# A change to a kernel

A Trainium2 kernel in raw Bass. Each change is traced through the code before it is run; then its result is given, and at the end why.

## The inputs

From the reference program:

~~~python
kernel_name = 'mk_flamingo_gated_d2_seqx_r8_0ed603'
~~~

The reference program's inputs, by name, type and shape:

~~~text
x: float32 [32, 64, 128]
ctx_1024: float32 [32, 64, 128]
mask_Bx1xS2_ik1: int32 [32, 1, 64]
g_xattn: float32 [2]
g_ffn: float32 [2]
L0_ffn_U1: float32 [128, 32]
L0_ffn_V1: float32 [32, 512]
L0_ffn_b1: float32 [512]
L0_ffn_U2: float32 [512, 32]
L0_ffn_V2: float32 [32, 128]
L0_ffn_b2: float32 [128]
L1_xattn_Wq: float32 [128, 128]
L1_xattn_bq: float32 [128]
L1_xattn_Wk: float32 [128, 128]
L1_xattn_bk: float32 [128]
L1_xattn_Wv: float32 [128, 128]
L1_xattn_bv: float32 [128]
L1_xattn_Wo: float32 [128, 128]
L1_xattn_bo: float32 [128]
L1_ffn_in_proj_w: float32 [384, 128]
L1_ffn_in_proj_b: float32 [384]
L1_ffn_out_proj_w: float32 [128, 128]
L1_ffn_out_proj_b: float32 [128]
L1_ffn_ln1_g: float32 [128]
L1_ffn_ln1_b: float32 [128]
L1_ffn_ln2_g: float32 [128]
L1_ffn_ln2_b: float32 [128]
L1_ffn_wg: float32 [128, 8]
L1_ffn_w1: float32 [8, 128, 512]
L1_ffn_b1: float32 [8, 512]
L1_ffn_w2: float32 [8, 512, 128]
L1_ffn_b2: float32 [8, 128]
~~~

## The kernel

This version passes the check below. Parts that the changes do not touch are left out, as marked.

~~~python
from contextlib import ExitStack
import concourse.bass as bass
from concourse import mybir
F32 = mybir.dt.float32
BF16 = mybir.dt.bfloat16
I32 = mybir.dt.int32
I16 = mybir.dt.int16
ALU = mybir.AluOpType
ACT = mybir.ActivationFunctionType
AX_X = mybir.AxisListType.X
P = 128
D = 128
NB, NS = 32, 64
T = NB * NS // P
G = 4
TG = T // G
GT = TG * P
KEYS = 64
R = 32
FC = 4
H0 = 16
HD0 = D // H0
H1, HD1 = 4, 32
L, N = 32, 64
E = 8
CAP = NB * NS // E
EPS = 1e-5
SCALE_A = 1.0 / 16.0 ** 0.5
KEEP_A = 1.0 / (1.0 - 0.1 / (128 * 256))
SCALE_C = float(HD0) ** -0.5
SCALE_D = float(HD1) ** -0.5
MASKED = -1e30
A, B, C, SA, LN1, LN2 = range(6)
BQ, BK, BV, IPB, L1G, L1B, FB1 = 0, 1, 2, 3, 6, 7, 8
NCOLS = FB1 + FC
J_KT0, J_VT0, J_KT1, J_VT1, J_KT2, J_VT2, J_KT3, J_VT3 = range(8)
J_KT = (J_KT0, J_KT1, J_KT2, J_KT3)
J_VT = (J_VT0, J_VT1, J_VT2, J_VT3)
J_WC = J_VT3 + 1
J_BACK = J_WC + 4
W1_ORDER = [4, 5, 6, 7, 0, 1, 2, 3]
RING = (6, 7, 0, 1, 2, 3)
JOB_BANK = (5, 4, 7, 4, 7, 5, 7, 5, 5, 4, 5, 4, 7, 7)
def selected_by(g, e, half=1):
    return 2 * (g * (E - 1) + e - 1) + half + 1
def program(nc, x, ctxt, ctx_cols, mask, gates4, ffn_in, ffn_w, b2,
            xattn_w, bo, self_w, cols, ipb, opb, ln1g, ln1b, ln2g, ln2b, wg, w1b, w2, mb2, out):
    with ExitStack() as ctx:
        def sb(name, shape, dt=F32):
            return ctx.enter_context(nc.sbuf_tensor(name, shape, dt))
        def sem(name):
            return ctx.enter_context(nc.semaphore(name))
        def row(v):
            return v.rearrange("(o n) -> o n", o=1)
        def spread(ap, k):
            return ap.unsqueeze(1).to_broadcast([P, k, ap.shape[1]])
        def along(ap, k):
            return ap.unsqueeze(len(ap.shape)).to_broadcast([*ap.shape, k])
        ps = ctx.enter_context(nc.psum_tensor("ps", [P, 8, 512], F32))
        x0, x1, x2, x3 = (sb(f"x{i}", [P, T, D]) for i in range(4))
# ... lines 61 to 66 left out
        stats = sb("stats", [P, T, 6])
        mv = sb("mv", [P, T, 2])
        veps = sb("veps", [P, T])
        rstd = sb("rstd", [P, T])
        mrstd = sb("mrstd", [P, T])
        nmr = sb("nmr", [P, T])
# ... lines 73 to 152 left out
        ident_ready, moe_const = sem("ident_ready"), sem("moe_const")
        prep_filled, prep_taken, k_masked, v_masked, vo_ready, c8_ready, c8_filled = (
            sem(n) for n in ("prep_filled", "prep_taken", "k_masked", "v_masked", "vo_ready", "c8_ready", "c8_filled"))
        gates_ready, bo_ready = sem("gates_ready"), sem("bo_ready")
        mbias_ready = sem("mbias_ready")
        dve_own = sem("dve_own")
        stats_ready, rstd_ready, norm_ready = (
            [sem(f"{n}{s}") for s in range(6)] for n in ("stats_ready", "rstd_ready", "norm_ready"))
        xT_filled, xT_ready = ([sem(f"{n}{s}") for s in range(4)] for n in ("xT_filled", "xT_ready"))
        vo_filled = sem("vo_filled")
        negmax_ready, prob_a, prob_c, shifted, exped, x1_ready, x3_ready = (
            sem(n) for n in ("negmax_ready", "prob_a", "prob_c", "shifted", "exped", "x1_ready", "x3_ready"))
        score_filled, probT_filled, probT_ready, pv_filled = (
            [sem(f"{n}{k}") for k in "ac"] for n in ("score_filled", "probT_filled", "probT_ready", "pv_filled"))
        w1_filled, w1_ready, low_out_filled, low_out_ready = (
            sem(n) for n in ("w1_filled", "w1_ready", "low_out_filled", "low_out_ready"))
        h_filled, h_ready, ffn_filled, xb2_ready = (
            sem(n) for n in ("h_filled", "h_ready", "ffn_filled", "xb2_ready"))
        qc_filled, qc_ready = sem("qc_filled"), sem("qc_ready")
        qd_filled, qd_ready, kd_filled, kd_ready, vd_filled, vd_ready = (
            sem(n) for n in ("qd_filled", "qd_ready", "kd_filled", "kd_ready", "vd_filled", "vd_ready"))
        sd_filled, sd_shifted, sd_exped, pdT_ready, od_filled, od_ready, op_filled, xr_ready = (
            sem(n) for n in ("sd_filled", "sd_shifted", "sd_exped", "pdT_ready", "od_filled", "od_ready",
                             "op_filled", "xr_ready"))
        kblk_zero, vd3_ready, rsd_ready, sd_weighed, kd_half_ready, od_half_ready = (
            sem(n) for n in ("kblk_zero", "vd3_ready", "rsd_ready", "sd_weighed", "kd_half_ready", "od_half_ready"))
        quad_ready, rep_filled, c8blk_ready, gk_ready, gkT_filled, gkT_ready, sum_ready = (
            sem(n) for n in ("quad_ready", "rep_filled", "c8blk_ready", "gk_ready", "gkT_filled", "gkT_ready", "sum_ready"))
        hatT_filled, y1T_ready, lg_filled, lsh_ready, lexp_ready, chosen_ready, count_filled = (
            sem(n) for n in ("hatT_filled", "y1T_ready", "lg_filled", "lsh_ready", "lexp_ready",
                             "chosen_ready", "count_filled"))
        last_res_ready = sem("last_res_ready")
        odd_hat_ready = sem("odd_hat_ready")
        kept_ready, gate_ready, kept0_ready = (sem(n) for n in ("kept_ready", "gate_ready", "kept0_ready"))
        expert_filled, opened, selected, y1b_filled, xf_ready, res_ready = (
            sem(n) for n in ("expert_filled", "opened", "selected", "y1b_filled", "xf_ready", "res_ready"))
        def tiles(g):
            return range(g * TG, (g + 1) * TG)
        def grp(g):
            return slice(g * TG, (g + 1) * TG)
        def head_out(g, h):
            b = 4 - g % 2 * 4
            return ps[HD1 * h:HD1 * h + HD1, b:b + 4, :].rearrange("p k (q r l) -> p k q r l", q=TG, r=H1)[:, :, :, h, :]
        def y1b_bank(g):
            return 5 - g % 2
        def key_cols(batch):
            c = (batch // 8 * TG + batch % 4) * P + batch % 8 // 4 * KEYS
            return slice(c, c + KEYS)
        def slot(t):
            return t // TG * TG + t % 2 * 2 + t % TG // 2
        block = ctx.enter_context(nc.Block())
        @block.sync
        def _(sp):
            ov = out.rearrange("(t b) s d -> (b s) t d", b=2)
            def load_x(g):
                sp.dma_start(x0[:, grp(g), :], x[:, grp(g), :]).then_inc(ld_x[g], 16)
            def load_ctx(g):
                sp.dma_start(ctxv[:, grp(g), :], ctxt[:, grp(g), :]).then_inc(ld_ctx[g], 16)
            def load_ctxT(g):
                sp.dma_start(ctxT[:, g * GT:(g + 1) * GT], ctx_cols[:, g * GT:(g + 1) * GT]).then_inc(ld_ctxT[g], 16)
            load_x(0)
            load_x(1)
            load_ctxT(0)
            sp.dma_start(wT[:, :, :], xattn_w).then_inc(ld_w, 16)
            sp.dma_start(mrow[:, :], mask.rearrange("b o s -> o (b s)")).then_inc(ld_mask, 16)
            load_x(2)
            load_ctxT(1)
            load_x(3)
            load_ctxT(2)
            load_ctxT(3)
            load_ctx(0)
            load_ctx(1)
            load_ctx(2)
            load_ctx(3)
            sp.dma_start(ffi[:, :], ffn_in).then_inc(ld_inner, 16)
            sp.dma_start(ffw[:, :, :], ffn_w).then_inc(ld_ffn, 16)
            sp.dma_start(b2g[:, :], row(b2).to_broadcast([P, D])).then_inc(ld_b2, 16)
            sp.dma_start(bo16[:, :], row(bo).to_broadcast([P, D])).then_inc(ld_bo, 16)
            sp.dma_start(ipT[:, :, :], self_w).then_inc(ld_ip, 16)
            sp.dma_start(w1T[:, :, :, :], w1b).then_inc(ld_w1, 16)
            sp.dma_start(w2s[:, :, :, :], w2).then_inc(ld_w2, 16)
            for dst, v in ((obb, opb), (l1gb, ln1g), (l1bb, ln1b), (l2gb, ln2g), (l2bb, ln2b)):
                sp.dma_start(dst[:, :], row(v).to_broadcast([P, D])).then_inc(ld_bc, 16)
            sp.dma_start(wgs[:, :], wg).then_inc(ld_moe, 16)
            sp.dma_start(mb2s[:, :], mb2).then_inc(ld_moe, 16)
            for g in range(G):
                if g < G - 1:
                    sp.wait_ge(res_ready, g + 1)
                else:
                    sp.wait_ge(last_res_ready, 1)
                sp.dma_start(ov[:, grp(g), :], res[:, grp(g), :]).then_inc(stored, 16)
            sp.wait_ge(stored, 16 * G)
        @block.gpsimd
        def _(pool):
            own = [0]
            def after(ins):
                own[0] += 1
                ins.then_inc(pool_own, 1)
                pool.wait_ge(pool_own, own[0])
            nc.gpsimd.memset(minus_half[:, :], -0.5)
            after(nc.gpsimd.memset(ident[:, :], 0.0))
            nc.gpsimd.affine_select(out=ident[:, :], in_=ident[:, :], compare_op=ALU.not_equal, fill=1.0,
                                    base=0, pattern=[[-1, P]], channel_multiplier=1).then_inc(ident_ready, 1)
            nc.gpsimd.memset(ones[:, :], 1.0).then_inc(ident_ready, 1)
            def rsqrt(s, g):
                pool.wait_ge(stats_ready[s], g + 1)
                nc.gpsimd.tensor_tensor(rstd[:, grp(g)], veps[:, grp(g)], minus_half[:, :],
                                        ALU.pow).then_inc(rstd_ready[s], 1)
            def rsqrt_shift(s, g):
                pool.wait_ge(stats_ready[s], g + 1)
                after(nc.gpsimd.tensor_tensor(rstd[:, grp(g)], veps[:, grp(g)], minus_half[:, :], ALU.pow))
                after(nc.gpsimd.tensor_tensor(mrstd[:, grp(g)], mv[:, grp(g), 0], rstd[:, grp(g)], ALU.mult))
                nc.gpsimd.tensor_scalar(nmr[:, grp(g)], mrstd[:, grp(g)], -1.0, None, ALU.mult).then_inc(rstd_ready[s], 1)
            def mask_heads(buf, jobs, g):
                pool.wait_ge(prep_taken, jobs[g] + 1)
                v = buf[:, g * GT:(g + 1) * GT].rearrange("p (r h) -> p r h", h=H0)
                nc.gpsimd.tensor_tensor(v, v, spread(head_mask[:, :], GT // H0), ALU.mult).then_inc(
                    v_masked if jobs is J_VT else k_masked, 1)
            def add_b2(g):
                pool.wait_ge(x1_ready, g + 1)
                nc.gpsimd.tensor_tensor(xb2[:, grp(g), :], x1[:, grp(g), :], spread(b2g[:, :], TG),
                                        ALU.add).then_inc(xb2_ready, 1)
            def final_base(g):
                pool.wait_ge(norm_ready[SA], g + 1)
                nc.gpsimd.tensor_tensor(xf[:, grp(g), :], x3[:, grp(g), :], spread(l2bb[:, :], TG),
                                        ALU.add).then_inc(xf_ready, 1)
            def zero_keys(c):
                nc.gpsimd.memset(hT[:, c, :], 0.0).then_inc(kblk_zero, 1)
            def self_base(g):
                pool.wait_ge(norm_ready[SA], g + 1)
                nc.gpsimd.tensor_tensor(xr[:, grp(g), :], xn[:, grp(g), :], spread(obb[:, :], TG),
                                        ALU.add).then_inc(xr_ready, 1)
            after(nc.gpsimd.memset(head_mask[:, :], 1.0))
            after(nc.gpsimd.affine_select(out=head_mask[:, :], in_=head_mask[:, :], compare_op=ALU.is_ge, fill=0.0,
                                          base=0, pattern=[[-HD0, H0]], channel_multiplier=1))
            after(nc.gpsimd.affine_select(out=head_mask[:, :], in_=head_mask[:, :], compare_op=ALU.is_ge, fill=0.0,
                                          base=HD0 - 1, pattern=[[HD0, H0]], channel_multiplier=-1))
            rsqrt(A, 0)
            rsqrt(A, 1)
            mask_heads(vmT, J_VT, 0)
            rsqrt(A, 2)
            rsqrt(A, 3)
            pool.wait_ge(gates_ready, 1)
            pool.wait_ge(ld_b2, 16)
            after(nc.gpsimd.tensor_scalar(b2g[:, :], b2g[:, :], gates[:, 2:3], None, ALU.mult))
            mask_heads(vmT, J_VT, 1)
            mask_heads(kmT, J_KT, 0)
            rsqrt(B, 0)
            pool.wait_ge(ld_bo, 16)
            nc.gpsimd.tensor_scalar(bo16[:, :], bo16[:, :], 1.0 / H0, None, ALU.mult).then_inc(bo_ready, 1)
            mask_heads(kmT, J_KT, 1)
            add_b2(0)
            rsqrt(B, 1)
            rsqrt(B, 2)
            rsqrt(B, 3)
            rsqrt(C, 0)
            mask_heads(kmT, J_KT, 2)
            mask_heads(kmT, J_KT, 3)
            add_b2(1)
            add_b2(2)
            add_b2(3)
            rsqrt(C, 1)
            mask_heads(vmT, J_VT, 2)
            rsqrt(C, 2)
            pool.wait_ge(low_out_filled, G)
            zero_keys(0)
            zero_keys(1)
            rsqrt(C, 3)
            pool.wait_ge(ld_bc, 16 * 5)
            nc.gpsimd.tensor_scalar(l2gb[:, :], l2gb[:, :], gates[:, 3:4], None, ALU.mult).then_inc(moe_const, 1)
            after(nc.gpsimd.tensor_scalar(l2bb[:, :], l2bb[:, :], gates[:, 3:4], None, ALU.mult))
            zero_keys(2)
            zero_keys(3)
            mask_heads(vmT, J_VT, 3)
            rsqrt(SA, 0)
            rsqrt(SA, 1)
            rsqrt(SA, 2)
            rsqrt(SA, 3)
            nc.gpsimd.tensor_copy(identb[:, :], ident[:, :]).then_inc(moe_const, 1)
            nc.gpsimd.affine_select(out=tri[:, :], in_=ones[:, :], compare_op=ALU.is_ge, fill=0.0, base=0,
                                    pattern=[[1, P]], channel_multiplier=-1).then_inc(moe_const, 1)
            nc.gpsimd.iota(rank8[:, :], pattern=[[-1, E]], base=E, channel_multiplier=0,
                           allow_small_or_imprecise_dtypes=True).then_inc(moe_const, 1)
            after(nc.gpsimd.memset(rep8[:, :, :], 0.0))
            nc.gpsimd.affine_select(out=rep8[:, :, :], in_=rep8[:, :, :], compare_op=ALU.not_equal, fill=1.0, base=0,
                                    pattern=[[0, T], [-1, E]], channel_multiplier=1).then_inc(moe_const, 1)
            pool.wait_ge(norm_ready[SA], G)
            for g in range(G):
                self_base(g)
            for g in range(G - 1):
                pool.wait_ge(rsd_ready, g + 1)
                nc.gpsimd.tensor_tensor(pd[:, g, :, :], pd[:, g, :, :], along(rsd[:, g, :], L),
                                        ALU.mult).then_inc(sd_weighed, 1)
            pool.wait_ge(pdT_ready, G)
            for g in range(G):
                final_base(g)
            for g in range(G):
                (rsqrt_shift if g < 2 else rsqrt)(LN1, g)
            rsqrt_shift(LN2, 0)
            for g in range(G - 1):
                if g + 1 < G - 1:
                    rsqrt_shift(LN2, g + 1)
                pool.wait_ge(norm_ready[LN2], g + 1)
                after(nc.gpsimd.tensor_tensor(hat[:, grp(g), :], hat[:, grp(g), :], spread(l2gb[:, :], TG), ALU.mult))
                nc.gpsimd.tensor_tensor(res[:, grp(g), :], hat[:, grp(g), :], xf[:, grp(g), :],
                                        ALU.add).then_inc(res_ready, 1)
            rsqrt(LN2, G - 1)
        @block.scalar
        def _(act):
            def take(j, dst, src, **kw):
                act.wait_ge(prep_filled, j + 1)
                fn = ACT.Identity if kw else ACT.Copy
                nc.scalar.activation(dst, src, fn, **kw).then_inc(prep_taken, 1)
            def job(j):
                return ps[:, JOB_BANK[j], :]
            def take_wc(i):
                e = W1_ORDER[2 * i]
                take(J_WC + i, wcT[:, e:e + 2, :], job(J_WC + i)[:, 0:2 * (P + 1)].rearrange("p (e n) -> p e n", e=2))
            def take_back(i):
                e = W1_ORDER[4 * i]
                take(J_BACK + i, wc[:, e:e + 4, :], job(J_BACK + i).rearrange("p (e n) -> p e n", e=4))
            def take_kt(g):
                take(J_KT[g], kmT[:, g * GT:(g + 1) * GT], job(J_KT[g]), bias=col[:, BK:BK + 1], scale=1.0)
            def take_vt(g):
                take(J_VT[g], vmT[:, g * GT:(g + 1) * GT], job(J_VT[g]), bias=col[:, BV:BV + 1], scale=1.0)
            def normalise(s, g, src, dst):
                act.wait_ge(rstd_ready[s], g + 1)
                for t in tiles(g):
                    ins = nc.scalar.activation(dst[:, t, :], src[:, t, :], ACT.Identity,
                                               bias=nmr[:, t:t + 1], scale=rstd[:, t:t + 1])
                ins.then_inc(norm_ready[s], 1)
            def take_xT(s, g):
                act.wait_ge(xT_filled[s], g + 1)
                nc.scalar.activation(xT[:, g * GT:(g + 1) * GT], ps[:, g, :], ACT.Copy).then_inc(xT_ready[s], 1)
            def take_xT_by_n(g):
                act.wait_ge(xT_filled[SA], g + 1)
                nc.scalar.activation(xnl[:, :, 8 * g:8 * g + 8].rearrange("p n l -> p l n"),
                                     ps[:, g, :].rearrange("p (l n) -> p l n", n=N), ACT.Copy).then_inc(xT_ready[SA], 1)
            def take_probT(k, g):
                act.wait_ge(probT_filled[k], g + 1)
                nc.scalar.activation(probT[:, g, :, :], ps[:, g, 0:2 * P].rearrange("p (i q) -> p i q", i=2),
                                     ACT.Copy).then_inc(probT_ready[k], 1)
            def take_inner_weights(b):
                act.wait_ge(w1_filled, 1)
                nc.scalar.activation(w1c[:, :, :], ps[:, b, :].rearrange("p (c n) -> p c n", c=FC),
                                     ACT.Copy).then_inc(w1_ready, 1)
            def take_low_out(g):
                act.wait_ge(low_out_filled, g + 1)
                if g >= 2:
                    act.wait_ge(ffn_filled, g - 1)
                nc.scalar.activation(low_out[g % 2][:, :], ps[:, g, :], ACT.Copy).then_inc(low_out_ready, 1)
            def gelu(g, c):
                act.wait_ge(h_filled, g * FC + c + 1)
                nc.scalar.activation(hT[:, c, g * GT:(g + 1) * GT], ps[:, 4 + c % 2, :], ACT.Gelu_apprx_tanh,
                                     bias=col[:, FB1 + c:FB1 + c + 1], scale=1.0).then_inc(h_ready, 1)
            def exp_a(g):
                act.wait_ge(negmax_ready, g + 1)
                for i in range(TG):
                    q = g * TG + i
                    ins = nc.scalar.activation(prob[:, q, :], ps[:, g, i * KEYS:(i + 1) * KEYS], ACT.Exp,
                                               bias=negmax[:, q:q + 1], scale=SCALE_A, accum_out=ssum[:, q, 0:1])
                ins.then_inc(prob_a, 1)
            def exp_c(g):
                act.wait_ge(shifted, g + 1)
                v = prob[:, grp(g), :]
                nc.scalar.activation(v, v, ACT.Exp, scale=SCALE_C).then_inc(exped, 1)
            def take_qc(g):
                act.wait_ge(qc_filled, g + 1)
                nc.scalar.activation(qcT[:, g * GT:(g + 1) * GT], ps[:, g, :], ACT.Identity,
                                     bias=col[:, BQ:BQ + 1], scale=1.0).then_inc(qc_ready, 1)
            def take_queries(g):
                act.wait_ge(qd_filled, g + 1)
                act.wait_ge(norm_ready[C], G)
                nc.scalar.activation(qdT[:, :, 8 * g:8 * g + 8], ps[:, g, :].rearrange("p (n l) -> p n l", n=N),
                                     ACT.Identity, bias=col[:, IPB:IPB + 1], scale=1.0).then_inc(qd_ready, 1)
            def take_key_blocks(g):
                act.wait_ge(kd_filled, g + 1)
                act.wait_ge(kblk_zero, FC)
                for h in range(H1 if g < 2 else 2):
                    hs = slice(HD1 * h, HD1 * h + HD1)
                    ins = nc.scalar.activation(kblk[hs, :, h, 8 * g:8 * g + 8],
                                               ps[hs, 7, :].rearrange("p (n l) -> p n l", n=N),
                                               ACT.Identity, bias=col[hs, IPB + 1:IPB + 2], scale=1.0)
                ins.then_inc(kd_ready, 1)
            def take_heads(g):
                act.wait_ge(od_filled, g + 1)
                for h in range(H1 if g < 2 else 2):
                    hs = slice(HD1 * h, HD1 * h + HD1)
                    ins = nc.scalar.activation(oT[hs, 16 * g:16 * g + 16, :].rearrange("p (q k) l -> p k q l", k=4),
                                               head_out(g, h), ACT.Identity, bias=col[hs, IPB + 2:IPB + 3], scale=1.0)
                ins.then_inc(od_ready, 1)
            def take_hatT(g):
                act.wait_ge(hatT_filled, g + 1)
                nc.scalar.activation(y1T[:, g * GT:(g + 1) * GT], ps[:, g, :], ACT.Identity,
                                     bias=col[:, L1B:L1B + 1], scale=col[:, L1G:L1G + 1]).then_inc(y1T_ready, 1)
            nc.scalar.dma_start(gates_in[:, :], gates4.rearrange("(o n) -> o n", o=1).to_broadcast([P, 4])).then_inc(ld_gate, 16)
            nc.scalar.dma_start(col[:, :], cols).then_inc(ld_col, 16)
            act.wait_ge(ld_gate, 16)
# ... lines 451 to 554 left out
            def open_sum(g):
                act.wait_ge(expert_filled, g * E + 1)
                act.wait_ge(kept0_ready, 1)
                for t in tiles(g):
                    ins = nc.scalar.activation(acc[:, t, :], ps[:, RING[g * E % len(RING)],
                                                                t % TG * P:(t % TG + 1) * P], ACT.Copy,
                                               scale=kept0[:, t:t + 1])
                ins.then_inc(opened, 1)
# ... lines 563 to 566 left out
            for g in range(G - 1):
                normalise(LN2, g, xr, hat)
                if g + 2 < G:
                    open_sum(g + 2)
        @block.tensor
        def _(pe):
            def mm(o, lhsT, rhs, start=True, stop=True):
                return nc.tensor.matmul(o, lhsT, rhs, start=start, stop=stop)
            def job(j):
                return ps[:, JOB_BANK[j], :]
            def transpose4(dst, src):
                for i in range(4):
                    ins = nc.tensor.transpose(dst[:, i * P:(i + 1) * P], src(i), ident[:, :])
                return ins
            def x_transposes(s, g):
                pe.wait_ge(norm_ready[s], g + 1)
                transpose4(ps[:, g, :], lambda i: xn[:, g * TG + i, :]).then_inc(xT_filled[s], 1)
            def prob_transposes(k, g):
                pe.wait_ge(prob_a if k == 0 else prob_c, g + 1)
                for i in range(2):
                    q = g * TG + 2 * i
                    ins = nc.tensor.transpose(ps[:, g, i * P:(i + 1) * P],
                                              prob[:, q:q + 2, :].rearrange("p t k -> p (t k)"), ident[:, :])
                ins.then_inc(probT_filled[k], 1)
# ... lines 591 to 611 left out
            def wc_half(j, i):
                o = job(J_WC + j)
                pe.wait_ge(ld_w2, 16)
                pe.wait_ge(ld_w1, 16)
                e = W1_ORDER[2 * j + i]
                for c in range(FC):
                    ins = mm(o[:, i * (P + 1):(i + 1) * (P + 1)], w2s[:, e, c, :], w1T[:, e, c, :],
                             start=(c == 0), stop=(c == FC - 1))
                if i == 1:
                    ins.then_inc(prep_filled, 1)
            def back_job(j):
                o = job(J_BACK + j)
                pe.wait_ge(prep_taken, J_WC + 2 * (j + 1))
                transpose4(o, lambda i: wcT[:, W1_ORDER[4 * j + i], 0:P]).then_inc(prep_filled, 1)
            def kt_job(g):
                pe.wait_ge(ld_ctxT[g], 16)
                mm(job(J_KT[g]), wT[:, 0, :], ctxT[:, g * GT:(g + 1) * GT]).then_inc(prep_filled, 1)
            def vt_job(g):
                mm(job(J_VT[g]), wT[:, 1, :], ctxT[:, g * GT:(g + 1) * GT]).then_inc(prep_filled, 1)
# ... lines 631 to 643 left out
            def scores_c(g):
                pe.wait_ge(qc_ready, g + 1)
                pe.wait_ge(k_masked, g + 1)
                for t in tiles(g):
                    for b in range(2):
                        c = slot(t) % TG * KEYS
                        ins = mm(ps[64 * b:64 * b + 64, g, c:c + KEYS],
                                 qcT[:, t * P + 64 * b:t * P + 64 * b + 64], kmT[:, key_cols(2 * t + b)])
                ins.then_inc(score_filled[1], 1)
            def values_out(g):
                pe.wait_ge(v_masked, g + 1)
                for i in range(TG):
                    c = (g * TG + i) * P
                    ins = mm(ps[:, 7, i * P:(i + 1) * P], vmT[:, c:c + P], wT[:, 3, :])
                ins.then_inc(vo_filled, 1)
            def hidden(g, c):
                pe.wait_ge(w1_ready, 1)
                pe.wait_ge(xT_ready[B], g + 1)
                mm(ps[:, 4 + c % 2, :], w1c[:, c, :], xT[:, g * GT:(g + 1) * GT]).then_inc(h_filled, 1)
            def inner_weights(b):
                mm(ps[:, b, :], ffi[:, 0:P], ffi[:, P:P + FC * P]).then_inc(w1_filled, 1)
            def low_out_sums(g):
                pe.wait_ge(h_ready, (g + 1) * FC)
                if g == 0:
                    pe.wait_ge(ld_ffn, 16)
                for c in range(FC):
                    ins = mm(ps[R * c:R * c + R, g, :], u2[:, c, :], hT[:, c, g * GT:(g + 1) * GT])
                ins.then_inc(low_out_filled, 1)
            def ffn_out(g):
                pe.wait_ge(low_out_ready, g + 1)
                for i in range(TG):
                    ins = mm(ps[:, g, i * P:(i + 1) * P], low_out[g % 2][:, i * P:(i + 1) * P], v2)
                ins.then_inc(ffn_filled, 1)
            def query_c(g):
                pe.wait_ge(xT_ready[C], g + 1)
                mm(ps[:, g, :], wT[:, 2, :], xT[:, g * GT:(g + 1) * GT]).then_inc(qc_filled, 1)
            def query_d(g):
                pe.wait_ge(xT_ready[SA], g + 1)
                mm(ps[:, g, :], ipT[:, 0, :], xnl[:, :, 8 * g:8 * g + 8]).then_inc(qd_filled, 1)
            def keys_d(g):
                pe.wait_ge(xT_ready[SA], g + 1)
                mm(ps[:, 7, :], ipT[:, 1, :], xnl[:, :, 8 * g:8 * g + 8]).then_inc(kd_filled, 1)
# ... lines 686 to 828 left out
            def self_values(g):
                for i in range(TG):
                    q = g * TG + i
                    ins = mm(ps[:, 4 + g, i * P:(i + 1) * P], xnl[:, 4 * q:4 * q + 4, :].rearrange("p n l -> p (n l)"),
                             ipT[:, 2, :])
                ins.then_inc(vd_filled, 1)
# ... lines 835 to 838 left out
            def head_scores(g):
                for i in range(TG):
                    for k in range(4):
                        n = 4 * (g * TG + i) + k
                        ins = mm(ps[L * k:L * k + L, g, i * P:(i + 1) * P], qdT[:, n, :],
                                 kblk[:, n, :, :].rearrange("p h m -> p (h m)"))
                ins.then_inc(sd_filled, 1)
# ... lines 846 to 862 left out
            head_scores(1)
            self_values(2)
            self_values(3)
            head_scores(2)
            head_scores(3)
            for g in range(G):
                head_values(g)
            pe.wait_ge(od_ready, G)
            pe.wait_ge(od_half_ready, 2)
            for g in range(G):
                for i in range(TG):
                    t = g * TG + i
                    for b in range(2):
                        ins = mm(ps[64 * b:64 * b + 64, g, i * P:(i + 1) * P], oT[:, :, 2 * t + b], ipT[:, 3, :])
                ins.then_inc(op_filled, 1)
            pe.wait_ge(ld_moe, 16 * 2)
            pe.wait_ge(ld_w2, 16)
            def expert(i):
                g, e = divmod(i, E)
                pe.wait_ge(y1T_ready, G if i == 5 else g + 1)
                before = i - len(RING)
                if before >= 0 and before % E == 0:
                    pe.wait_ge(opened, before // E + 1)
                elif before >= 0:
                    pe.wait_ge(selected, selected_by(*divmod(before, E)))
                for t in range(TG):
                    c = g * GT + t * P
                    ins = mm(ps[:, RING[i % len(RING)], t * P:(t + 1) * P], y1T[:, c:c + P], wc[:, e, :])
                ins.then_inc(expert_filled, 1)
            def logits(g):
                pe.wait_ge(y1T_ready, g + 1)
                for t in tiles(g):
                    ins = mm(ps[:, 4, t * E:(t + 1) * E], y1T[:, t * P:(t + 1) * P], wgs[:, :])
                return ins
            def hat_transposes(g):
                if g < 2:
                    pe.wait_ge(norm_ready[LN1], g + 1)
                else:
                    pe.wait_ge(odd_hat_ready, g - 1)
                transpose4(ps[:, g, :], lambda i: hat[:, g * TG + i, :]).then_inc(hatT_filled, 1)
            hat_transposes(0)
            nc.tensor.transpose(ps[0:E, 5, 0:P], wcT[:, :, P], ident[:, :]).then_inc(c8_filled, 1)
            pe.wait_ge(prep_taken, J_BACK + 2)
            expert(0)
            hat_transposes(1)
            logits(0)
            hat_transposes(2)
            logits(1)
            hat_transposes(3)
            logits(2)
            logits(3).then_inc(lg_filled, 1)
            pe.wait_ge(moe_const, 5)
            pe.wait_ge(c8_ready, 1)
            mm(ps[:, 5, P:2 * P], rep8[:, :, :].rearrange("e t f -> e (t f)"), c8[:, :]).then_inc(rep_filled, 1)
            expert(1)
            pe.wait_ge(chosen_ready, 1)
            mm(ps[:, 4, T * E:2 * T * E], tri[:, :], chosen[:, :, :].rearrange("p t e -> p (t e)"), stop=False)
            for t in range(T - 1):
                ins = mm(ps[:, 4, (T + t + 1) * E:2 * T * E], ones[:, :], spread(chosen[:, t, :], T - 1 - t),
                         start=False, stop=(t == T - 2))
            ins.then_inc(count_filled, 1)
            def y1_rows(g):
                if g == 0:
                    pe.wait_ge(c8blk_ready, 1)
                else:
                    pe.wait_ge(gkT_ready, 1)
                if g > 1:
                    pe.wait_ge(sum_ready, g - 1)
                for i, t in enumerate(tiles(g)):
                    mm(ps[:, y1b_bank(g), i * P:(i + 1) * P], y1T[:, t * P:(t + 1) * P], ident[:, :],
                       start=(i == 0), stop=False)
            def gated_biases(g):
                pe.wait_ge(gkT_ready, 1)
                rows = slice(TG * E * g, TG * E * (g + 1))
                for i in range(TG):
                    ins = mm(ps[:, y1b_bank(g), i * P:(i + 1) * P], gkT[rows, :], c8blk[rows, i, :],
                             start=False, stop=(i == TG - 1))
                ins.then_inc(y1b_filled, 1)
            for i in range(2, G * E):
                expert(i)
                if i == 5:
                    y1_rows(0)
                    pe.wait_ge(gk_ready, 1)
                    nc.tensor.transpose(ps[:, 4, 2 * P:3 * P], gk[:, :, :].rearrange("p t e -> p (t e)"),
                                        ident[:, :]).then_inc(gkT_filled, 1)
                if i == 7:
                    gated_biases(0)
                if i > E and i % E == 3:
                    y1_rows(i // E)
                    gated_biases(i // E)
        @block.vector
        def _(dve):
            own = [0]
            def mark(ins):
                own[0] += 1
                ins.then_inc(dve_own, 1)
            def settle():
                dve.wait_ge(dve_own, own[0])
            def statistics(s, g, src):
                for t in tiles(g):
                    ins = nc.vector.bn_stats(stats[:, t, :], src[:, t, :])
                mark(ins)
                settle()
                for t in tiles(g):
                    ins = nc.vector.bn_aggr(mv[:, t, :], stats[:, t, :])
                mark(ins)
                settle()
                nc.vector.tensor_scalar(veps[:, grp(g)], mv[:, grp(g), 1], EPS, None, ALU.add).then_inc(stats_ready[s], 1)
            def normalise(s, g, src, dst, ready=None):
                dve.wait_ge(rstd_ready[s], g + 1)
                for t in tiles(g):
                    ins = nc.vector.tensor_scalar(dst[:, t, :], src[:, t, :], mv[:, t, 0:1], rstd[:, t:t + 1],
                                                  ALU.subtract, ALU.mult)
                ins.then_inc(ready or norm_ready[s], 1)
            def by_slot(buf, g, half):
                return buf[:, g * TG + 2 * half:g * TG + 2 * half + 2, :]
            def mask_bias(g):
                for b in range(2):
                    m = mrow[:, 2 * g * TG * KEYS:2 * (g + 1) * TG * KEYS].rearrange(
                        "o (i j b k) -> o b j i k", i=2, j=2, b=2)
                    c = (2 * g + b) * TG * KEYS
                    ins = nc.vector.tensor_scalar(
                        mbias[:, c:c + TG * KEYS].rearrange("o (j i k) -> o j i k", j=2, i=2), m[:, b], 0.0, MASKED,
                        ALU.is_equal, ALU.mult)
                ins.then_inc(mbias_ready, 1)
            def take_key_blocks(g):
                dve.wait_ge(kd_filled, g + 1)
                dve.wait_ge(kblk_zero, FC)
                for h in range(2, H1):
                    hs = slice(HD1 * h, HD1 * h + HD1)
                    ins = nc.vector.tensor_scalar(kblk[hs, :, h, 8 * g:8 * g + 8],
                                                  ps[hs, 7, :].rearrange("p (n l) -> p n l", n=N),
                                                  col[hs, IPB + 1:IPB + 2], None, ALU.add)
                ins.then_inc(kd_half_ready, 1)
            def row_maxima(g):
                dve.wait_ge(score_filled[0], g + 1)
                mark(nc.vector.tensor_reduce(mx[:, grp(g), 0], ps[:, g, 0:TG * KEYS].rearrange("p (t k) -> p t k", k=KEYS),
                                             axis=AX_X, op=ALU.max))
                settle()
                nc.vector.tensor_scalar(negmax[:, grp(g)], mx[:, grp(g), 0], -SCALE_A, None,
                                        ALU.mult).then_inc(negmax_ready, 1)
            def row_factors(g):
                dve.wait_ge(prob_a, g + 1)
                mark(nc.vector.reciprocal(rsum[:, grp(g), 0], ssum[:, grp(g), 0]))
                settle()
                mark(nc.vector.tensor_scalar(fac[:, grp(g)], rsum[:, grp(g), 0], gates[:, 0:1], KEEP_A, ALU.mult, ALU.mult))
            def residual_a(g):
                dve.wait_ge(pv_filled[0], g + 1)
                settle()
                for t in tiles(g):
                    i, half = t % 2, t % TG // 2
                    q = slot(t)
                    ins = nc.vector.scalar_tensor_tensor(x1[:, t, :], ps[:, 6 if half else g, i * P:(i + 1) * P],
                                                         fac[:, q:q + 1], x0[:, t, :], ALU.mult, ALU.add)
                ins.then_inc(x1_ready, 1)
            def take_vo(g):
                dve.wait_ge(vo_filled, g + 1)
                dve.wait_ge(bo_ready, 1)
                nc.vector.tensor_tensor(vo[:, grp(g), :], ps[:, 7, :].rearrange("p (t n) -> p t n", n=D),
                                        spread(bo16[:, :], TG), ALU.add).then_inc(vo_ready, 1)
            def residual_b(g):
                dve.wait_ge(ffn_filled, g + 1)
                dve.wait_ge(xb2_ready, g + 1)
                mark(nc.vector.scalar_tensor_tensor(x2[:, grp(g), :], ps[:, g, :].rearrange("p (t n) -> p t n", n=D),
                                                    gates[:, 2:3], xb2[:, grp(g), :], ALU.mult, ALU.add))
            def shift_scores(g):
                dve.wait_ge(score_filled[1], g + 1)
                s = ps[:, g, 0:TG * KEYS]
                mark(nc.vector.tensor_reduce(mx[:, grp(g), :], s.rearrange("p (t j h) -> p t h j", h=H0, j=KEYS // H0),
                                             axis=AX_X, op=ALU.max))
                settle()
                nc.vector.tensor_tensor(prob[:, grp(g), :].rearrange("p t (j h) -> p t j h", h=H0),
                                        s.rearrange("p (t j h) -> p t j h", h=H0, j=KEYS // H0),
                                        over_keys(mx[:, grp(g), :]), ALU.subtract).then_inc(shifted, 1)
            def over_keys(v):
                return v.unsqueeze(2).to_broadcast([P, TG, KEYS // H0, H0])
            def weigh_scores(g):
                dve.wait_ge(exped, g + 1)
                mark(nc.vector.tensor_reduce(ssum[:, grp(g), :], prob[:, grp(g), :].rearrange("p t (j h) -> p t h j", h=H0),
                                             axis=AX_X, op=ALU.add))
                settle()
                mark(nc.vector.reciprocal(rsum[:, grp(g), :], ssum[:, grp(g), :]))
                settle()
                v = prob[:, grp(g), :].rearrange("p t (j h) -> p t j h", h=H0)
                nc.vector.tensor_tensor(v, v, over_keys(rsum[:, grp(g), :]), ALU.mult).then_inc(prob_c, 1)
            def residual_c(g):
                dve.wait_ge(pv_filled[1], g + 1)
                for half in range(2):
                    ins = nc.vector.scalar_tensor_tensor(
                        by_slot(x3, g, half), ps[:, 6 if half else g, 0:2 * P].rearrange("p (i n) -> p i n", i=2),
                        gates[:, 1:2], by_slot(x2, g, half), ALU.mult, ALU.add)
                ins.then_inc(x3_ready, 1)
            dve.wait_ge(ld_x[0], 16)
            statistics(A, 0, x0)
            dve.wait_ge(ld_x[1], 16)
            statistics(A, 1, x0)
            normalise(A, 0, x0, xn)
            dve.wait_ge(ld_x[2], 16)
            statistics(A, 2, x0)
            dve.wait_ge(ld_mask, 16)
            mask_bias(0)
            dve.wait_ge(ld_x[3], 16)
            statistics(A, 3, x0)
            mask_bias(1)
            mask_bias(2)
            row_maxima(0)
            normalise(A, 1, x0, xn)
            normalise(A, 2, x0, xn)
            dve.wait_ge(gates_ready, 1)
            row_factors(0)
            normalise(A, 3, x0, xn)
            residual_a(0)
            dve.wait_ge(x1_ready, 1)
            statistics(B, 0, x1)
            row_maxima(1)
            row_maxima(2)
            mask_bias(3)
            normalise(B, 0, x1, xn)
# ... lines 1081 to 1096 left out
            residual_b(0)
            settle()
            statistics(C, 0, x2)
            normalise(C, 0, x2, xn)
            residual_b(1)
            settle()
            statistics(C, 1, x2)
            residual_b(2)
            settle()
            statistics(C, 2, x2)
            normalise(C, 1, x2, xn)
# ... lines 1108 to 1110 left out
            residual_b(3)
            settle()
            statistics(C, 3, x2)
            weigh_scores(0)
# ... lines 1115 to 1143 left out
            def take_values(g):
                dve.wait_ge(vd_filled, g + 1)
                nc.vector.tensor_copy(vd[:, grp(g), :], ps[:, 4 + g, :].rearrange("p (i n) -> p i n",
                                                                                  n=D)).then_inc(vd_ready, 1)
            def shift_heads(g):
                dve.wait_ge(sd_filled, g + 1)
                s = ps[:, g, :].rearrange("p (r m) -> p r m", m=L)
                mark(nc.vector.tensor_reduce(mxd[:, g, :], s, axis=AX_X, op=ALU.max))
                settle()
                nc.vector.tensor_tensor(pd[:, g, :, :], s, along(mxd[:, g, :], L), ALU.subtract).then_inc(sd_shifted, 1)
            def sum_heads(g):
                dve.wait_ge(sd_exped, g + 1)
                mark(nc.vector.tensor_reduce(sumd[:, g, :], pd[:, g, :, :], axis=AX_X, op=ALU.add))
                settle()
                nc.vector.reciprocal(rsd[:, g, :], sumd[:, g, :]).then_inc(rsd_ready, 1)
            def transpose_heads(g):
                nc.vector.transpose(pdT[:, g, :, :].rearrange("p r m -> p (r m)"),
                                    pd[:, g, :, :].rearrange("p r m -> p (r m)")).then_inc(pdT_ready, 1)
            take_values(0)
            take_values(1)
            shift_heads(0)
            shift_heads(1)
            take_values(2)
            sum_heads(0)
            shift_heads(2)
            sum_heads(1)
            dve.wait_ge(sd_weighed, 1)
            transpose_heads(0)
            shift_heads(3)
            sum_heads(2)
            dve.wait_ge(sd_weighed, 2)
            transpose_heads(1)
            sum_heads(3)
            dve.wait_ge(rsd_ready, G)
            mark(nc.vector.tensor_tensor(pd[:, 3, :, :], pd[:, 3, :, :], along(rsd[:, 3, :], L), ALU.mult))
            dve.wait_ge(sd_weighed, 3)
            transpose_heads(2)
            settle()
            transpose_heads(3)
            def take_heads(g):
                dve.wait_ge(od_filled, g + 1)
                for h in range(2, H1):
                    hs = slice(HD1 * h, HD1 * h + HD1)
                    ins = nc.vector.tensor_scalar(oT[hs, 16 * g:16 * g + 16, :].rearrange("p (q k) l -> p k q l", k=4),
                                                  head_out(g, h), col[hs, IPB + 2:IPB + 3], None, ALU.add)
                ins.then_inc(od_half_ready, 1)
            take_heads(2)
            take_heads(3)
            nc.vector.tensor_reduce(quad[:, :], head_mask[:, :].rearrange("p (q j) -> p j q", j=TG), axis=AX_X,
                                    op=ALU.add).then_inc(quad_ready, 1)
            for g in range(G):
                dve.wait_ge(op_filled, g + 1)
                dve.wait_ge(xr_ready, g + 1)
                mark(nc.vector.tensor_tensor(xr[:, grp(g), :], ps[:, g, :].rearrange("p (t n) -> p t n", n=D),
                                             xr[:, grp(g), :], ALU.add))
                settle()
                statistics(LN1, g, xr)
            for g in (2, 3):
                normalise(LN1, g, xr, hat, odd_hat_ready)
            dve.wait_ge(c8_filled, 1)
            dve.wait_ge(ld_moe, 16 * 2)
            nc.vector.tensor_tensor(c8[:, :], ps[0:E, 5, 0:P], mb2s[:, :], ALU.add).then_inc(c8_ready, 1)
            dve.wait_ge(lg_filled, 1)
            l8 = ps[:, 4, 0:T * E].rearrange("p (t e) -> p t e", e=E)
            mark(nc.vector.tensor_reduce(lmax[:, :], l8, axis=AX_X, op=ALU.max))
            settle()
            nc.vector.tensor_tensor(lsh[:, :, :], l8, along(lmax[:, :], E), ALU.subtract).then_inc(lsh_ready, 1)
            dve.wait_ge(moe_const, 5)
            dve.wait_ge(lsh_ready, 1)
            mark(nc.vector.scalar_tensor_tensor(ranked[:, :, :], lsh[:, :, :], 0.0, spread(rank8[:, :], T),
                                                ALU.is_equal, ALU.mult))
            settle()
            mark(nc.vector.tensor_reduce(best[:, :], ranked[:, :, :], axis=AX_X, op=ALU.max))
            settle()
            nc.vector.tensor_tensor(chosen[:, :, :], ranked[:, :, :], along(best[:, :], E),
                                    ALU.is_equal).then_inc(chosen_ready, 1)
            dve.wait_ge(lexp_ready, 1)
            mark(nc.vector.tensor_reduce(lsum[:, :], lexp[:, :, :], axis=AX_X, op=ALU.add))
            settle()
            nc.vector.reciprocal(gate[:, :], lsum[:, :]).then_inc(gate_ready, 1)
            dve.wait_ge(count_filled, 1)
            dve.wait_ge(chosen_ready, 1)
            nc.vector.scalar_tensor_tensor(kept[:, :, :].rearrange("p t e -> p (t e)"), ps[:, 4, T * E:2 * T * E], float(CAP) + 0.5,
                                           chosen[:, :, :].rearrange("p t e -> p (t e)"), ALU.is_le,
                                           ALU.mult).then_inc(kept_ready, 1)
            dve.wait_ge(kept_ready, 1)
            nc.vector.tensor_copy(kept0[:, :], kept[:, :, 0]).then_inc(kept0_ready, 1)
            dve.wait_ge(gate_ready, 1)
            nc.vector.tensor_tensor(gk[:, :, :], kept[:, :, :], along(gate[:, :], E), ALU.mult).then_inc(gk_ready, 1)
            def select(i):
                g, e = divmod(i, E)
                dve.wait_ge(expert_filled, i + 1)
                if e == 1:
                    dve.wait_ge(opened, g + 1)
                for half in range(2):
                    if e > 1:
                        dve.wait_ge(selected, selected_by(g, e - 1, half))
                    t = g * TG + 2 * half
                    nc.vector.copy_predicated(acc[:, t:t + 2, :], along(kept[:, t:t + 2, e].bitcast(I16), D),
                                              ps[:, RING[i % len(RING)], half * 2 * P:(half + 1) * 2 * P].rearrange(
                                                  "p (t n) -> p t n", n=D)).then_inc(selected, 1)
            def finish_sum(g):
                dve.wait_ge(selected, selected_by(g, E - 1))
                dve.wait_ge(gate_ready, 1)
                dve.wait_ge(y1b_filled, g + 1)
                for i, t in enumerate(tiles(g)):
                    ins = nc.vector.scalar_tensor_tensor(xr[:, t, :], acc[:, t, :], gate[:, t:t + 1],
                                                         ps[:, y1b_bank(g), i * P:(i + 1) * P], ALU.mult, ALU.add)
                ins.then_inc(sum_ready, 1)
                dve.wait_ge(sum_ready, g + 1)
                statistics(LN2, g, xr)
            dve.wait_ge(kept_ready, 1)
            for i in range(G * E):
                if i % E > 0:
                    select(i)
                elif i > 0:
                    finish_sum(i // E - 1)
            g = G - 1
            finish_sum(g)
            dve.wait_ge(moe_const, 1)
            for t in tiles(g):
                ins = nc.vector.scalar_tensor_tensor(hat[:, t, :], xr[:, t, :], mv[:, t, 0:1], l2gb[:, :],
                                                     ALU.subtract, ALU.mult)
            mark(ins)
            settle()
            dve.wait_ge(rstd_ready[LN2], g + 1)
            dve.wait_ge(xf_ready, G)
            for t in tiles(g):
                ins = nc.vector.scalar_tensor_tensor(res[:, t, :], hat[:, t, :], rstd[:, t:t + 1], xf[:, t, :],
                                                     ALU.mult, ALU.add)
            ins.then_inc(last_res_ready, 1)
def arranged(inputs):
    import numpy as np
    a = {k: np.asarray(v) for k, v in inputs.items()}
    ctx = a["ctx_1024"]
    ctx_cols = ctx.reshape(G, 2, TG, NS, D).transpose(4, 0, 2, 1, 3).reshape(D, NB * NS)
    xattn_w = np.stack([a[f"L1_xattn_W{k}"].T for k in "kvqo"], axis=1)
    self_w = np.stack([*(w.T for w in a["L1_ffn_in_proj_w"].reshape(3, D, D)), a["L1_ffn_out_proj_w"].T], axis=1)
    cols = np.stack([a["L1_xattn_bq"], a["L1_xattn_bk"], a["L1_xattn_bv"], *a["L1_ffn_in_proj_b"].reshape(3, D),
                     a["L1_ffn_ln1_g"], a["L1_ffn_ln1_b"], *a["L0_ffn_b1"].reshape(FC, P)], axis=1)
    ffn_in = np.concatenate([a["L0_ffn_U1"].T, a["L0_ffn_V1"]], axis=1)
    ffn_w = np.stack([np.tile(a["L0_ffn_V2"], (FC, 1)),
                      a["L0_ffn_U2"].reshape(FC, P, R).transpose(1, 0, 2).reshape(P, FC * R)], axis=1)
    w1 = a["L1_ffn_w1"].reshape(E, D, FC, P).transpose(3, 0, 2, 1)
    w1b = np.concatenate([w1, a["L1_ffn_b1"].reshape(E, FC, P, 1).transpose(2, 0, 1, 3)], axis=3)
    w2 = a["L1_ffn_w2"].reshape(E, FC, P, D).transpose(2, 0, 1, 3)
    x_rows = a["x"].reshape(T, P, D).transpose(1, 0, 2)
    ctx_rows = ctx.reshape(G, 2, TG, NS, D).transpose(1, 3, 0, 2, 4).reshape(P, T, D)
    return [("x", x_rows), ("ctx", ctx_rows), ("ctx_cols", ctx_cols), ("mask", a["mask_Bx1xS2_ik1"]),
            ("gates", np.concatenate([a["g_xattn"], a["g_ffn"]])),
            ("ffn_in", ffn_in), ("ffn_w", ffn_w), ("b2", a["L0_ffn_b2"]), ("xattn_w", xattn_w), ("bo", a["L1_xattn_bo"]), ("self_w", self_w), ("cols", cols),
            ("ipb", a["L1_ffn_in_proj_b"]),
            ("opb", a["L1_ffn_out_proj_b"]), ("ln1g", a["L1_ffn_ln1_g"]), ("ln1b", a["L1_ffn_ln1_b"]),
            ("ln2g", a["L1_ffn_ln2_g"]), ("ln2b", a["L1_ffn_ln2_b"]), ("wg", a["L1_ffn_wg"]),
            ("w1b", w1b), ("w2", w2), ("mb2", a["L1_ffn_b2"])]
def kernel(**inputs):
    import numpy as np
    import concourse.bacc as bacc
    from concourse.bass_utils import run_bass_kernel_spmd
    nc = bacc.Bacc("TRN2", target_bir_lowering=False, num_devices=1)
    arrays, args = {}, []
    for name, a in arranged(inputs):
        a = np.ascontiguousarray(a)
        arrays[f"in_{name}"] = a
        args.append(nc.dram_tensor(f"in_{name}", a.shape, mybir.dt.from_np(a.dtype), kind="ExternalInput").ap())
    args.append(nc.dram_tensor("out", (NB, NS, D), F32, kind="ExternalOutput").ap())
    program(nc, *args)
    r = run_bass_kernel_spmd(nc, [arrays], core_ids=[0])
    return r.results[0]["out"]
~~~

## The check

Each version is built for the chip and then run in the instruction-level simulator with its race detector on. The run must end, and the outputs must be finite and agree with the reference within bounds. A version can fail by a data race, a semaphore race, a deadlock, NaN or inf, wrong values, a read of memory that it has not written, or a refusal by the build. The simulator fills memory that was never written with NaN and refuses most reads of bytes that still belong to an earlier tile. The race detector takes semaphore waits and drains, with what follows from them, as order. Queue order serves between TensorE's matmuls and transposes, except in the row-tile case below; on another engine it does not order a compute instruction's write after an earlier compute instruction's read, whatever the distance. It also counts as data races, when nothing orders them, two engines on one PSUM bank and 32-partition quadrant, reads included; two matmuls from different row tiles of one tiling mode into one bank and quadrant; and two Pool instructions in which different Q7 cores both read or both write the same 16 partitions, the cores being counted from each operand's start partition. A wait on an engine's compute instruction covers its earlier compute instructions. Most reads of SBUF or PSUM bytes last written under another tensor's name are refused, padding included.

## Change 1, to the kernel above

~~~diff
--- before.py
+++ after.py
@@ -256,10 +256,12 @@
             nc.gpsimd.memset(ones[:, :], 1.0).then_inc(ident_ready, 1)
             def rsqrt(s, g):
                 pool.wait_ge(stats_ready[s], g + 1)
+                after(nc.gpsimd.tensor_scalar(veps[:, grp(g)], mv[:, grp(g), 1], EPS, None, ALU.add))
                 nc.gpsimd.tensor_tensor(rstd[:, grp(g)], veps[:, grp(g)], minus_half[:, :],
                                         ALU.pow).then_inc(rstd_ready[s], 1)
             def rsqrt_shift(s, g):
                 pool.wait_ge(stats_ready[s], g + 1)
+                after(nc.gpsimd.tensor_scalar(veps[:, grp(g)], mv[:, grp(g), 1], EPS, None, ALU.add))
                 after(nc.gpsimd.tensor_tensor(rstd[:, grp(g)], veps[:, grp(g)], minus_half[:, :], ALU.pow))
                 after(nc.gpsimd.tensor_tensor(mrstd[:, grp(g)], mv[:, grp(g), 0], rstd[:, grp(g)], ALU.mult))
                 nc.gpsimd.tensor_scalar(nmr[:, grp(g)], mrstd[:, grp(g)], -1.0, None, ALU.mult).then_inc(rstd_ready[s], 1)
@@ -965,14 +967,13 @@
                 settle()
                 for t in tiles(g):
                     ins = nc.vector.bn_aggr(mv[:, t, :], stats[:, t, :])
-                mark(ins)
-                settle()
-                nc.vector.tensor_scalar(veps[:, grp(g)], mv[:, grp(g), 1], EPS, None, ALU.add).then_inc(stats_ready[s], 1)
+                ins.then_inc(stats_ready[s], 1)
             def normalise(s, g, src, dst, ready=None):
                 dve.wait_ge(rstd_ready[s], g + 1)
                 for t in tiles(g):
-                    ins = nc.vector.tensor_scalar(dst[:, t, :], src[:, t, :], mv[:, t, 0:1], rstd[:, t:t + 1],
-                                                  ALU.subtract, ALU.mult)
+                    ins = nc.vector.scalar_tensor_tensor(dst[:, t, :], src[:, t, :], mv[:, t, 0:1],
+                                                         rstd[:, t:t + 1].to_broadcast([P, D]),
+                                                         ALU.subtract, ALU.mult)
                 ins.then_inc(ready or norm_ready[s], 1)
             def by_slot(buf, g, half):
                 return buf[:, g * TG + 2 * half:g * TG + 2 * half + 2, :]
@@ -1261,6 +1262,7 @@
             g = G - 1
             finish_sum(g)
             dve.wait_ge(moe_const, 1)
+            dve.wait_ge(stats_ready[LN2], G)
             for t in tiles(g):
                 ins = nc.vector.scalar_tensor_tensor(hat[:, t, :], xr[:, t, :], mv[:, t, 0:1], l2gb[:, :],
                                                      ALU.subtract, ALU.mult)
~~~

### Trace

1. Hunks in order.
 - Pool `rsqrt` and `rsqrt_shift`: each gains a Pool `tensor_scalar` from `mv[:, grp(g), 1]` into `veps[:, grp(g)]`, shape [128,4], wrapped in `after` (`pool_own`).
 - DVE `statistics`: drops mark, settle and the DVE write of `veps`. `stats_ready[s]` now rides on the last `bn_aggr`.
 - DVE `normalise`: `tensor_scalar` with two pointer scalars becomes `scalar_tensor_tensor`, with `rstd[:, t:t+1]` broadcast to [P, D].
 - Tail of DVE: adds `dve.wait_ge(stats_ready[LN2], G)`.

2. Is `mv` complete when Pool reads it? For g=0, tiles 0..3, four `bn_aggr` issue and the fourth increments `stats_ready[s]` to 1. Pool has `pool.wait_ge(stats_ready[s], g + 1)`, and a wait on an engine's compute instruction covers its earlier compute instructions. The same holds at g=3, value 4. The new read is ordered.

3. Is `veps` complete before `pow`? `after` does `ins.then_inc(pool_own, 1)` and `pool.wait_ge(pool_own, own[0])`, with `own[0]` running. The printed `pool_own` increments all come from `after`, so the extra ones shift count and wait together. The write lands before `ALU.pow` reads it. All operands start at partition 0, so each Q7 core keeps its own 16 partitions.

4. Does the next stage's Pool write of `veps` collide with the older `pow` read? Queue order gives nothing here. Take g=0, A to B: `pow` increments `rstd_ready[A]`; DVE `normalise(A, 0)` waits on it; DVE later increments `stats_ready[B]`, on which Pool waits before writing. The chain closes. For LN1 to LN2 at g=0: the last `nmr` instruction increments `rstd_ready[LN1]` after waited steps, ACT uses it for `hat`, PE transposes after `norm_ready[LN1]`, experts follow, and DVE `finish_sum` waits `selected` and `y1b_filled` before `stats_ready[LN2]`. At g=3, DVE `normalise(LN1, 3)` waits `rstd_ready[LN1]` itself.

5. Pool is a new reader of `mv` column 1. Can the following stage's `bn_aggr` overwrite it too soon? The reading instruction is waited for by `after`, then `pow` leads to `rstd_ready`. The same chains as step 4 reach DVE before its next `bn_aggr` on that group: A by the printed normalises, LN1 as above. For B, C and SA some callers are left out, but `residual_b(g)` waits `ffn_filled`, which descends from `norm_ready[B]` through `xT_ready[B]` and `h_ready`; the C queries and SA projections wait on their normalised tiles likewise. Different groups touch disjoint bytes of `mv`.

6. What did the removed settle protect on DVE? One item is `mv` for later DVE readers. `normalise` waits `rstd_ready[s]`, which follows Pool's wait on `stats_ready[s]`, so `bn_aggr` is covered. Another is `stats`, read by `bn_aggr` and rewritten by the next stage's `bn_stats`: the same path through `stats_ready` and `rstd_ready` orders it. Results older than `bn_stats` are still covered by the retained first `settle()`.

7. The tail is the exception: it reads `mv[:, t, 0:1]` into `hat` before `dve.wait_ge(rstd_ready[LN2], g + 1)`. Without another wait the Trainium skill's VectorE page warns that a same-engine read after write can be stale. The added wait on `stats_ready[LN2]` for 4 closes it: finish_sum runs for g=0,1,2 in the loop (i=8,16,24) and for 3 after it, giving exactly four increments, all already issued. No deadlock there.

8. Is the new DVE instruction legal and equal? Order is out, in0, scalar, in1, op0, op1, as in the tail's use. It gives (src − mean) × rstd, the former result. The broadcast [P,1] to [P,128] has step 0 along the free dimension; the source is SBUF fp32. `src` and `rstd` start in quadrant 0, as does the pointer scalar, so the VectorE quadrant hazard does not arise. `rstd` is written by Pool before `rstd_ready`.

9. Are the Pool operands legal? `mv` and `veps` are SBUF, [128,4] each, EPS is an immediate; Pool already reads `mv[:, grp(g), 0]`. Variance plus EPS matches the old value. Does anything else read `veps`? No other printed line does.

10. Is there a semaphore race on `stats_ready`? Only DVE increments it, once per group, with a retained settle on the following `bn_stats` between successive groups. Counts stay 1..4.

11. Weighing: no fault found. The riskiest new access is the tail's read of `mv` without the old settle, closed by `dve.wait_ge(stats_ready[LN2], G)`; next comes Pool's `mv` read against the next stage, closed through `rstd_ready`. The left-out callers carry a small doubt. The forecast is a pass.

Verdict before the run: it passes the check (chance of passing: 91 in 100).

### Result

The version passed the check. It also gave the right result on a Trainium2 chip.

## Why change 1 passed

A near version failed with a data race:

~~~text
RaceCondition: Single-core race (core 0)
READ(mv) without proper synchronization with prior op WRITE(mv) which is DVE instruction #457, but this READ is only synchronized with DVE instructions through #456.
Prior Instruction I-2347 : DVE BNStatsAggregate wait:S[dve_own]>=69 out=[dt.float32@mv_set+24:[[32, 128], [1, 2]]] in=[dt.float32@stats_set+72:[[96, 128], [1, 6]]] 
[cut]
~~~

From that version to this one:

~~~diff
--- before.py
+++ after.py
@@ -1263,4 +1263,5 @@
             finish_sum(g)
             dve.wait_ge(moe_const, 1)
+            dve.wait_ge(stats_ready[LN2], G)
             for t in tiles(g):
                 ins = nc.vector.scalar_tensor_tensor(hat[:, t, :], xr[:, t, :], mv[:, t, 0:1], l2gb[:, :],
~~~

The weakest place was the last group on the vector queue. `statistics` used to end with `mark(ins)`, `settle()` and a `veps` write; now the last `bn_aggr` carries `ins.then_inc(stats_ready[s], 1)` and `statistics` itself no longer waits for it on that engine. The tail then reads `mv[:, t, 0:1]` before `dve.wait_ge(rstd_ready[LN2], g + 1)`. `dve.wait_ge(stats_ready[LN2], G)` orders it: `finish_sum` has run four times, so the count is 4 once group 3's last `bn_aggr` completes, and a wait on an instruction covers its earlier ones.

The near version lacks exactly that line. Its message has a read of `mv` synchronized through #456 while #457, a `BNStatsAggregate`, wrote it. Read in elements, `mv_set+24` and `stats_set+72` both give tile 12, the first of group 3, which fits the `dve_own` wait on it. The reader is not named; likely it is the tail's first `scalar_tensor_tensor`.

The deciding rule, that queue order does not make a same-engine read after write safe, comes from the Trainium skill's VectorE page, and the message agrees. Elsewhere, printed readers of `mv` wait through `stats_ready` on Pool or `rstd_ready` on DVE.

The trace in hindsight. The forecast was right. Step 7 decided it: it found the one `mv` read placed ahead of the `rstd_ready` wait and counted four increments against `G`. Steps 2 and 3 close the new Pool reads and writes by `stats_ready` and `after`. Steps 4 and 5 rest partly on left-out lines: the calls that normalise groups 0 and 1 of LN1, and several callers for B, C and SA. The pass settles those doubts for the simulator's checker. The right result on the chip is one further observation and does not prove every ordering there.

To carry over. When a completion wait is removed from a helper on the vector queue because its next consumer moved to another engine, check every later same-engine reader of the result, especially one placed before the wait on the other engine's answer.
